# A change to a kernel

A Trainium2 kernel in raw Bass for eight cores. Each change is traced through the code before it is run; then its result is given, and at the end why.

## The inputs

From the reference program:

~~~python
kernel_name = 'mk_macaron_d1_jaxref_r8_21c69f'
_drawn_inputs = setup_inputs
def setup_inputs(seed: int=0):
    np.random.seed(seed)
    _w = jnp.asarray
    def _L0_attn_setup():
        import jax, jax.numpy as jnp
        import numpy as np
        HIDDEN = 256
        HEADS = 16
        HEAD_DIM = HIDDEN // HEADS
        key = jax.random.key(seed)
        kx, kq, kk, kv, ko = jax.random.split(key, 5)
        s = 1.0 / np.sqrt(HIDDEN)
        return {'x': jax.random.normal(kx, (2, 256, HIDDEN), dtype=jnp.float32), 'Wq': jax.random.normal(kq, (HIDDEN, HIDDEN), dtype=jnp.float32) * s, 'Wk': jax.random.normal(kk, (HIDDEN, HIDDEN), dtype=jnp.float32) * s, 'Wv': jax.random.normal(kv, (HIDDEN, HIDDEN), dtype=jnp.float32) * s, 'Wo': jax.random.normal(ko, (HIDDEN, HIDDEN), dtype=jnp.float32) * s}
    _L0_attn_in = _L0_attn_setup()
    def _L0_ffn_setup():
        import jax, jax.numpy as jnp
        import numpy as np
        HID = 256
        INTER = 1024
        NEXP = 8
        TOPK = 2
        EPS = 1e-05
        def _mock_fused_moe(x, selected_experts, routing_weights, expert_weight):
            y = jnp.einsum('bsh,hd->bsd', x, expert_weight)
            scale = routing_weights.sum(axis=-1, keepdims=True)
            return y * scale
        key = jax.random.key(seed)
        ks = jax.random.split(key, 6)
        s = lambda fan_in: 1.0 / np.sqrt(fan_in)
        return {'hidden_states': jax.random.normal(ks[0], (4, 512, HID), dtype=jnp.float32), 'gate_w': jax.random.uniform(ks[1], (HID, NEXP), jnp.float32, -s(HID), s(HID)), 'up_w': jax.random.uniform(ks[2], (HID, INTER), jnp.float32, -s(HID), s(HID)), 'down_w': jax.random.uniform(ks[3], (INTER, HID), jnp.float32, -s(INTER), s(INTER)), 'expert_weight': jax.random.normal(ks[4], (HID, HID), dtype=jnp.float32), 'ln_gamma': jnp.ones((HID,), jnp.float32), 'ln_beta': jnp.zeros((HID,), jnp.float32)}
    _L0_ffn_in = _L0_ffn_setup()
    _d = {'L0_attn_x': _L0_attn_in['x'], 'L0_attn_Wq': _L0_attn_in['Wq'], 'L0_attn_Wk': _L0_attn_in['Wk'], 'L0_attn_Wv': _L0_attn_in['Wv'], 'L0_attn_Wo': _L0_attn_in['Wo'], 'L0_ffn_gate_w': _L0_ffn_in['gate_w'], 'L0_ffn_up_w': _L0_ffn_in['up_w'], 'L0_ffn_down_w': _L0_ffn_in['down_w'], 'L0_ffn_expert_weight': _L0_ffn_in['expert_weight'], 'L0_ffn_ln_gamma': _L0_ffn_in['ln_gamma'], 'L0_ffn_ln_beta': _L0_ffn_in['ln_beta']}
    _x0 = _d['L0_attn_x']
    _d['L0_attn_x'] = jax.random.normal(jax.random.fold_in(jax.random.key(seed), 1), (1, 2048, 256), dtype=_x0.dtype)
    del _x0
    return _d
def setup_inputs(seed=0):
    import zlib
    import numpy as np
    out = dict(_drawn_inputs(seed))
    spreads = {'L0_ffn_ln_gamma': (1.0, 0.2), 'L0_ffn_ln_beta': (0.0, 0.1)}
    factors = {}
    for name, (base, spread) in spreads.items():
        noise = np.random.default_rng([zlib.crc32(name.encode()), seed]).standard_normal(out[name].shape)
        drawn = base * np.exp(spread * noise) if base else spread * noise
        out[name] = jnp.asarray(drawn.astype(out[name].dtype))
    for name, factor in factors.items():
        out[name] = (out[name] * factor).astype(out[name].dtype)
    return out
~~~

## The kernel

This version passes the check below. Parts that the changes do not touch are left out, as marked.

~~~python
from contextlib import ExitStack
from concourse import mybir
F32 = mybir.dt.float32
F32R = mybir.dt.float32r
BF16 = mybir.dt.bfloat16
ALU = mybir.AluOpType
ACT = mybir.ActivationFunctionType
AX = mybir.AxisListType
CORES = 8
P = 128
S = 2048
D = 256
I = 1024
E = 8
H = 16
DH = D // H
KC = D // P
IC = I // P
CH = 512
NC = S // CH
TC = CH // P
NT = S // P
OWN = S // CORES
OT = OWN // P
HALF = P * CORES
OTHERS = CORES - 1
TILES = HALF // P
HOME = {(0, 0): 0, (2, 0): 1}
G = 4
NG = H // G
YW = D + E
PARTS = 6 * DH
NSH = 3
NPR = 4
EPS = 1e-5
LOWEST = -3.0e38
SCALE = float(DH) ** -0.5
KB = 1024
OWNC = NC
TURN_AFTER = 3
TURN_B = 5
T1_AFTER = H + G + TURN_AFTER + 1
LAG = 3
def tiles_of(c):
    return TC if c < NC else OT
def first_query(t, kt):
    n = kt - TILES * t
    return 0 if n < 1 else P * (n - 1) // OTHERS // 2 * 2
def last_query(t, kt):
    n = kt - TILES * t
    return P if n < 1 else (P * n - 1) // OTHERS + 1
def make_order():
    order = []
    add = order.append
# ... lines 55 to 69 left out
        for at, g in turns:
# ... lines 71 to 74 left out
    def feed(rows, n, kind):
        while n > 0 and rows:
            step, t, *what = rows.pop(0)
            if step != "pause":
                add((kind, *what) if step == "max" else (step, t, *what))
            n -= step in ("max", "pause")
            while rows and rows[0][0] not in ("max", "pause"):
                add(rows.pop(0))
# ... lines 83 to 101 left out
    def statistics(kind, c):
        for j in range(tiles_of(c) if kind == "a" else TC):
            add(("stats", kind, c, j))
        add(("mean", kind, c))
    def normal_rows(kind, c):
        add(("root", kind, c))
        add(("rows", kind, c))
# ... lines 109 to 232 left out
ORDER, STEPS = make_order()
def numbered(*kinds):
    found = [e for e in ORDER if e[0] in kinds]
    return {e: n for n, e in enumerate(found)}
TURN = numbered("turn")
LN = {e[1:3]: n for e, n in numbered("mean").items()}
UP_RING = numbered("up", "k", "max0")
Y_RING = numbered("down", "v")
SHARED = {e: n for n, e in enumerate(e for e in ORDER if e[0] in ("q", "mturn", "accT", "attT", "proj")
                                     or e[0] == "turn" and e[3] == 0)}
MOE_RING = numbered("moe", "max0m", "s")
MAX0 = numbered("max0", "max0m")
MAX1 = numbered("max1")
MTURN = numbered("mturn")
GROUP_END = {(t, g): n + 1 for n, (t, g, kt) in enumerate(STEPS)}
def build(nc, x_in, need_col, need_row, wqT, wkT, wvT, woT, gate_w, up_w, down_w, expert_w, gamma, beta, out):
    def at(name, kb, shape, dt):
        return nc.alloc_sbuf_tensor_at(name, shape, dt, offset=16512 + int(kb * KB))
    with ExitStack() as ctx:
        def sem(name):
            return ctx.enter_context(nc.semaphore(name))
# ... lines 254 to 258 left out
        def tiny(name, shape, dt=F32):
            nonlocal small
            size = 4 if dt == F32 else 2
            for k in shape[1:]:
                size *= k
            t = at(name, small / KB, shape, dt)
            small += -(-size // 32) * 32
            return t
# ... lines 267 to 278 left out
        scratch = tiny("scratch", [P, 1])
        route = tiny("route", [P, 2])
        mxp = tiny("mxp", [P, OT, H, OT])
        mcol = tiny("mcol", [P, OT, H])
        inv = tiny("inv", [P, G])
        mneg = tiny("mneg", [P, G])
        mrest = tiny("mrest", [P, G])
        m_parts = tiny("m_parts", [P, NSH, G], BF16)
        assert small <= 7.9375 * KB
        WU, WD, WG = KC * I, IC * D, KC * YW
        wall = at("wall", 7.9375, [P, 2 * (WU + WD + WG)], F32R)
        wu = [wall[:, k * WU:(k + 1) * WU].rearrange("p (c n) -> p c n", c=KC) for k in range(2)]
        o = 2 * WU
        wd = [wall[:, o + k * WD:o + (k + 1) * WD].rearrange("p (c n) -> p c n", c=IC) for k in range(2)]
        o += 2 * WD
        wg = [wall[:, o + k * WG:o + (k + 1) * WG].rearrange("p (c n) -> p c n", c=KC) for k in range(2)]
        x = at("x", 44.0625, [P, 2, TC, D], F32)
        xn = at("xn", 52.0625, [P, TC, D], F32)
        xT = [[at(f"xT{b}{k}", 56.0625 + 8 * b + 4 * k, [P, KC, CH], F32R) for k in range(2)] for b in range(2)]
        hT = [at(f"hT{k}", 72.0625 + 16 * k, [P, IC, CH], F32R) for k in range(2)]
        K_late = [at(f"K{2 + k}", 72.0625 + 16 * k, [P, H, CH], BF16) for k in range(2)]
        relu = at("relu", 104.0625, [P, 2, CH], F32)
        sq = at("sq", 108.0625, [P, 2, CH], F32)
        pr = at("pr", 104.0625, [P, NPR, G, P], F32)
        moe = at("moe", 112.0625, [P, 2, D], F32)
        y = at("y", 114.0625, [P, 2, D], F32)
        yh = at("yh", 116.0625, [P, 2, D], F32)
        wp = [[at(f"wp{m}{k}", 118.0625 + 4 * m + 2 * k, [P, KC, D], F32R) for k in range(2)] for m in range(3)]
        parts = at("parts", 130.0625, [P, 2, 3, CH], BF16)
        rest = at("rest", 136.0625, [P, 2, CH], F32)
        K_early = [at(f"K{k}", 140.0625 + 16 * k, [P, H, CH], BF16) for k in range(2)]
        raw_u = at("raw_u", 140.0625, [P, KC, I], F32)
        raw_d = at("raw_d", 148.0625, [P, IC, D], F32)
        raw_g = at("raw_g", 156.0625, [P, KC, YW], F32)
        raw_w = at("raw_w", 158.1875, [P, 3, KC, D], F32)
        hT_own = [at(f"hT_own{k}", 140.0625 + 8 * k, [P, IC, OWN], F32R) for k in range(2)]
        V = at("V", 172.0625, [P, NT, H, DH + 1], F32)
        Q = at("Q", 189.0625, [P, OT, H, P], BF16)
        x_own = at("x_own", 197.0625, [P, OT, D], F32)
        ahead = at("ahead", 199.0625, [P, TILES, P], BF16)
        queries = at("queries", 201.0625, [P, P], F32)
        q_parts = at("q_parts", 202.0625, [P, 3, KC, P], BF16)
        q_rest = at("q_rest", 203.5625, [P, KC, P], F32)
        wo = at("wo", 52.0625, [P, KC, D], F32)
        sums = at("sums", 204.5625, [P, G, P], F32)
# ... lines 324 to 328 left out
        K = K_early + K_late
        ps = ctx.enter_context(nc.psum_tensor("ps", [P, 8, CH], F32))
        k_parts_d = nc.dram_tensor("k_parts_d", (KC, 3, P, S), BF16).ap()
        q_parts_d = nc.dram_tensor("q_parts_d", (KC, 3, P, OWN), BF16).ap()
        tile_loaded = [sem(f"tile_loaded{k}") for k in range(TC)]
        x_loaded = [sem(f"x_loaded{c}") for c in range(NC)]
        wu_loaded, wu2_loaded, wd_loaded, wg_loaded = (sem(n) for n in ("wu_loaded", "wu2_loaded", "wd_loaded", "wg_loaded"))
        wp_loaded, wo_loaded, gb_loaded, need_loaded = (sem(n) for n in ("wp_loaded", "wo_loaded", "gb_loaded", "need_loaded"))
        consts_ready, iota_ready, masks_ready = sem("consts_ready"), sem("iota_ready"), sem("masks_ready")
        w_hi, w_lo, gb_ready, eps_ready, act_own = (sem(n) for n in ("w_hi", "w_lo", "gb_ready", "eps_ready", "act_own"))
        ones_ready, v_ones, q_cleared = sem("ones_ready"), sem("v_ones"), sem("q_cleared")
        dve, pool = sem("dve"), sem("pool")
        stats_done, mv_ready, sd_ready, xn_ready = (sem(n) for n in ("stats_done", "mv_ready", "sd_ready", "xn_ready"))
        turned, xT_hi, xT_lo = (sem(n) for n in ("turned", "xT_hi", "xT_lo"))
        up_done, relu_done, sq_done, hi_done, lo_done = (sem(n) for n in ("up_done", "relu_done", "sq_done", "hi_done", "lo_done"))
        moe_done, y_done, route_ready, moe_scaled, y_summed = (
            sem(n) for n in ("moe_done", "y_done", "route_ready", "moe_scaled", "y_summed"))
        mv2_ready, sd2_ready, yh_ready, x_beta, x_done = (sem(n) for n in ("mv2_ready", "sd2_ready", "yh_ready", "x_beta", "x_done"))
        out_stored = sem("out_stored")
        pj_done, part_h, rest_done, part_m, part_l = (sem(n) for n in ("pj_done", "part_h", "rest_done", "part_m", "part_l"))
        vj_done, v_done = sem("vj_done"), sem("v_done")
        parts_stored = [sem(f"parts_stored{w}") for w in range(KC)]
        q_parts_stored = sem("q_parts_stored")
        k_stacked = [sem(f"k_stacked{c}") for c in range(NC)]
# ... lines 353 to 363 left out
        proj_done, x2_ready = sem("proj_done"), sem("x2_ready")
        def x_tile(c, j):
            if c == OWNC:
                return x_own[:, j]
            if (c, j) in HOME:
                return x_own[:, HOME[c, j]]
            return x[:, c % 2, j]
        def chunk_of(v):
            return min(v // TC, OWNC), v - TC * min(v // TC, OWNC)
        def width(c):
            return P * tiles_of(c)
        def hidden(c):
            return hT_own if c == OWNC else hT
        def diagonal(e):
            t, g, kt = STEPS[e]
            return kt >= CORES * t
        SPLIT_FFN = 3 + TC
        STACK = 16 * 3 * KC
        def shared_free(event):
            n = SHARED[event]
            if not n:
                return None
            kind, *what = next(e for e, m in SHARED.items() if m == n - 1)
            if kind == "turn":
                return xT_lo, TURN[(kind, *what)] + 1
            if kind == "q":
                return q_rest_done, what[0] + 1
            if kind == "mturn":
                return mrow_ready, MTURN[(kind, *what)] + 1
            if kind == "accT":
                return att_ready, NG * what[0] + what[1] + 1
            if kind == "attT":
                return attT_ready, what[0] + 1
            return x2_ready, what[0] + 1
        def ring_of(event):
            return MOE_RING if event in MOE_RING else UP_RING
        def bank_of(event):
            return 6 + MOE_RING[event] % 2 if event in MOE_RING else 2 + UP_RING[event] % 2
        def ring_free(ring, event):
            n = ring[event]
            if n < 2:
# ... lines 405 to 421 left out
        def _(sp):
            def load_rows(c):
                first = 1 if (c, 0) in HOME else 0
                if first:
                    sp.dma_start(x_tile(c, 0), x_in[c * CH:c * CH + P, :]).then_inc(x_loaded[c], 16)
                sp.dma_start(x[:, c % 2, first:], x_in[c * CH + first * P:(c + 1) * CH, :].rearrange("(t p) d -> p t d", p=P)).then_inc(x_loaded[c], 16)
            for k in range(TC):
                sp.dma_start(x_tile(0, k), x_in[k * P:(k + 1) * P, :]).then_inc(tile_loaded[k], 16)
            half = I // 2
            for k, loaded in enumerate((wu_loaded, wu2_loaded)):
                sp.dma_start(raw_u[:, :, k * half:(k + 1) * half],
                             up_w.rearrange("(c p) n -> p c n", p=P)[:, :, k * half:(k + 1) * half]).then_inc(loaded, 16)
            sp.dma_start(raw_g[:, :, 0:D], expert_w.rearrange("(c p) n -> p c n", p=P)).then_inc(wg_loaded, 16)
            sp.dma_start(raw_g[:, :, D:YW], gate_w.rearrange("(c p) n -> p c n", p=P)).then_inc(wg_loaded, 16)
            sp.dma_start(raw_d[:], down_w.rearrange("(c p) n -> p c n", p=P)).then_inc(wd_loaded, 16)
            load_rows(1)
            sp.dma_start(gam[:], gamma.rearrange("(a d) -> a d", a=1).broadcast_to([P, D])).then_inc(gb_loaded, 16)
            sp.dma_start(bet[:], beta.rearrange("(a d) -> a d", a=1).broadcast_to([P, D])).then_inc(gb_loaded, 16)
            for m, w in enumerate((wqT, wkT, wvT)):
                sp.dma_start(raw_w[:, m], w.rearrange("(c p) n -> p c n", p=P)).then_inc(wp_loaded, 16)
            sp.dma_start(need[:], need_col).then_inc(need_loaded, 16)
            sp.dma_start(mask[:], need_row.rearrange("(a k) -> a k", a=1).broadcast_to([P, HALF])).then_inc(need_loaded, 16)
            def ones_rows(c):
                sp.wait_ge(ones_ready, 2)
                sp.dma_start(K[c][PARTS:P], ones[:].rearrange("r (a s) -> r a s", a=1).broadcast_to([P - PARTS, H, CH])).then_inc(ones_loaded[c], 16)
            def stack(dst, first, src, repeat, done):
                r = first
                for part in range(3):
                    n = 3 - part
                    if repeat:
                        rows = src[part:part + 1].broadcast_to([n, *src.shape[1:]])
                    else:
                        rows = src[0:n].rearrange("a (d h) s -> (a d) h s", h=H)
                    sp.dma_start(dst[r:r + n * DH // KC], rows).then_inc(done, 16)
                    r += n * DH // KC
            for event in ORDER:
                kind, *what = event
                if kind == "rows" and what[0] == "b":
                    c = what[1]
                    if c + 2 < NC:
                        sp.wait_ge(xn_ready, LN[("b", c)] + 1)
                        load_rows(c + 2)
                elif kind == "k2":
                    c, w = what
                    if w == 0:
                        if c == 0:
                            sp.wait_ge(w_hi, SPLIT_FFN + 3)
                            sp.wait_ge(w_lo, SPLIT_FFN + 3)
                        if c >= 2:
                            sp.wait_ge(y_done, NT)
# ... lines 472 to 507 left out
        def _(gp):
            count = [0]
            def link(ins):
                count[0] += 1
                ins.then_inc(pool, 1)
                gp.wait_ge(pool, count[0])
            link(nc.gpsimd.memset(ident[:], 0.0))
            nc.gpsimd.affine_select(out=ident[:], in_=ident[:], compare_op=ALU.not_equal, fill=1.0, base=0,
                                    pattern=[[-1, P]], channel_multiplier=1).then_inc(consts_ready, 1)
            nc.gpsimd.iota(query_row[:], [[1, 1]], base=0, channel_multiplier=1,
                           allow_small_or_imprecise_dtypes=True).then_inc(iota_ready, 1)
            nc.gpsimd.iota(queries[:], [[1, P]], base=0, channel_multiplier=0,
                           allow_small_or_imprecise_dtypes=True).then_inc(iota_ready, 1)
            nc.gpsimd.memset(V[:, :, :, DH:DH + 1], 1.0).then_inc(v_ones, 1)
            def beta(v):
                c, j = chunk_of(v)
                gp.wait_ge(gb_ready, 2)
                nc.gpsimd.tensor_tensor(x_tile(c, j), x_tile(c, j), bet[:], ALU.add).then_inc(x_beta, 1)
            for event in ORDER:
                kind, *what = event
                if kind == "up":
                    c, i = what
                    u = IC * c + i
                    gp.wait_ge(relu_done, u + 1)
                    if u >= 2:
                        gp.wait_ge(lo_done, u - 1)
                    r = relu[:, u % 2, 0:width(c)]
                    nc.gpsimd.tensor_tensor(sq[:, u % 2, 0:width(c)], r, r, ALU.mult).then_inc(sq_done, 1)
                elif kind == "moe":
                    beta(what[0])
                elif kind == "k2":
                    n = KC * what[0] + what[1]
                    gp.wait_ge(part_m, n + 1)
                    nc.gpsimd.tensor_tensor(parts[:, n % 2, 2], rest[:, n % 2], parts[:, n % 2, 1], ALU.subtract).then_inc(part_l, 1)
                elif kind == "q2":
                    gp.wait_ge(q_part_m, what[0] + 1)
                    nc.gpsimd.tensor_tensor(q_parts[:, 2], q_rest[:], q_parts[:, 1], ALU.subtract).then_inc(q_part_l, 1)
                elif kind == "top":
                    t, g = what
                    n = NG * t + g
                    gp.wait_ge(top_ready, n + 1)
                    if n:
                        gp.wait_ge(top_turned, n)
                    link(nc.gpsimd.tensor_scalar(mneg[:], mcol[:, t, G * g:G * g + G], -1.0, None, ALU.mult))
                    link(nc.gpsimd.tensor_copy(m_parts[:, 0], mneg[:]))
                    link(nc.gpsimd.tensor_tensor(mrest[:], mneg[:], m_parts[:, 0], ALU.subtract))
                    link(nc.gpsimd.tensor_copy(m_parts[:, 1], mrest[:]))
                    nc.gpsimd.tensor_tensor(m_parts[:, 2], mrest[:], m_parts[:, 1], ALU.subtract).then_inc(m_parts_ready, 1)
        @block.scalar
        def _(act):
            def weight_hi(dst, src, loaded, n):
                act.wait_ge(loaded, n)
                nc.scalar.copy(dst, src).then_inc(w_hi, 1)
            def square(c, u):
                act.wait_ge(relu_done, u + 1)
                if u % IC == 0 and c:
                    act.wait_ge(y_done, TC * c)
                nc.scalar.activation(hidden(c)[0][:, u % IC], relu[:, u % 2, 0:width(c)], ACT.Square).then_inc(hi_done, 1)
            def root(ln, n):
                act.wait_ge(mv_ready, ln + 1)
                nc.scalar.activation(sd[:, 0:n], mv[:, 0:n, 1], ACT.Sqrt, bias=eps_t[:, 0:1]).then_inc(sd_ready, 1)
            def turned_hi(event):
                c, h = event[2:]
                n = TURN[event]
                act.wait_ge(turned, n + 1)
                nc.scalar.copy(xT[c % 2][0][:, :, OWN * h:OWN * h + OWN], ps[:, event[3], :].rearrange("p (k n) -> p k n", k=KC)).then_inc(xT_hi, 1)
            act.wait_ge(eps_ready, 1)
            nc.scalar.activation(scratch[:], eps_t[:], ACT.Sqrt).then_inc(act_own, 1)
            for event in ORDER:
# ... lines 577 to 587 left out
                elif kind == "root":
                    root(LN[tuple(what)], tiles_of(what[1]) if what[0] == "a" else TC)
                elif kind == "turn":
                    turned_hi(event)
                elif kind == "up":
                    c, i = what
                    u = IC * c + i
                    if c == 0 and i == 2:
                        weight_hi(wg[0], raw_g[:], wg_loaded, 32)
                    if c == 0 and 3 <= i < 3 + TC:
                        part = slice(IC // TC * (i - 3), IC // TC * (i - 2))
                        weight_hi(wd[0][:, part], raw_d[:, part], wd_loaded, 16)
                    act.wait_ge(up_done, u + 1)
                    if u >= 2:
                        act.wait_ge(sq_done, u - 1)
                        act.wait_ge(hi_done, u - 1)
                    if c == OWNC and i == 0:
                        act.wait_ge(pv_done, len(STEPS))
                    nc.scalar.activation(relu[:, u % 2, 0:width(c)], ps[:, bank_of(event), 0:width(c)], ACT.Relu).then_inc(relu_done, 1)
                    if i:
                        square(c, u - 1)
                    if i == IC - 1:
                        square(c, u)
                elif kind == "moe":
                    v = what[0]
                    act.wait_ge(route_ready, v + 1)
                    if v >= 2:
                        act.wait_ge(y_summed, v - 1)
                    nc.scalar.mul(moe[:, v % 2], ps[:, bank_of(event), 0:D], route[:, v % 2:v % 2 + 1]).then_inc(moe_scaled, 1)
                elif kind == "root2":
                    v = what[0]
                    act.wait_ge(mv2_ready, v + 1)
                    nc.scalar.activation(sd2[:, v % 2:v % 2 + 1], mv2[:, v % 2, 1:2], ACT.Sqrt, bias=eps_t[:, 0:1]).then_inc(sd2_ready, 1)
                elif kind == "k":
                    c, w = what
                    n = KC * c + w
                    act.wait_ge(pj_done, n + 1)
                    if c:
                        act.wait_ge(parts_stored[w], 16 * c)
                    nc.scalar.copy(parts[:, n % 2, 0], ps[:, bank_of(event), :]).then_inc(part_h, 1)
                elif kind == "k2":
                    n = KC * what[0] + what[1]
                    act.wait_ge(rest_done, n + 1)
                    nc.scalar.copy(parts[:, n % 2, 1], rest[:, n % 2]).then_inc(part_m, 1)
                elif kind == "v":
                    c, j = what
                    t = TC * c + j
                    act.wait_ge(vj_done, t + 1)
                    if t == 0:
                        act.wait_ge(v_ones, 1)
                    nc.scalar.copy(V[:, t, :, 0:DH], ps[:, 4 + Y_RING[event] % 2, 0:D].rearrange("p (h d) -> p h d", h=H)).then_inc(v_done, 1)
                elif kind == "q":
                    t = what[0]
                    act.wait_ge(q_done, t + 1)
                    if t:
                        act.wait_ge(q_parts_stored, 16 * KC * t)
                    nc.scalar.copy(q_parts[:, 0], ps[:, 0, 0:KC * P].rearrange("p (k n) -> p k n", k=KC)).then_inc(q_part_h, 1)
                elif kind == "q2":
                    act.wait_ge(q_rest_done, what[0] + 1)
                    nc.scalar.copy(q_parts[:, 1], q_rest[:]).then_inc(q_part_m, 1)
                elif kind == "s":
                    e = what[0]
                    t, g, kt = STEPS[e]
                    q0 = first_query(t, kt)
                    act.wait_ge(qk_done, e + 1)
                    if e == 0:
                        act.wait_ge(lo_done, IC * NC)
                    if e >= NPR:
                        act.wait_ge(pv_done, e - NPR + 1)
                    nc.scalar.activation(pr[:, e % NPR, :, q0:P], ps[:, bank_of(event), :].rearrange("p (j q) -> p j q", j=G)[:, :, q0:P],
                                         ACT.Exp, scale=SCALE).then_inc(exp_done, 1)
                elif kind == "acc":
                    t, g = what
                    act.wait_ge(pv_done, GROUP_END[(t, g)])
                    if (t, g) == (0, 0):
                        for loaded in ones_loaded:
                            act.wait_ge(loaded, 16)
                    if t:
                        act.wait_ge(acc_turned, NG * (t - 1) + g + 1)
                    nc.scalar.copy(sums[:, g], ps[:, 1, g * P:(g + 1) * P]).then_inc(acc_out, 1)
                elif kind == "attT":
                    t = what[0]
                    act.wait_ge(att_turned, t + 1)
                    if t:
                        act.wait_ge(proj_done, t)
                    nc.scalar.copy(attT[:], ps[:, 0, 0:KC * P].rearrange("p (k n) -> p k n", k=KC)).then_inc(attT_ready, 1)
        @block.vector
        def _(v_):
            count = [0]
            def link(ins):
                count[0] += 1
                ins.then_inc(dve, 1)
                v_.wait_ge(dve, count[0])
            def weight_lo(dst, src, hi, n):
                v_.wait_ge(w_hi, n)
                nc.vector.tensor_tensor(dst, src, hi.bitcast(F32), ALU.subtract).then_inc(w_lo, 1)
            stats_count = [0]
            def ln_stats(part, c, j):
                if part == "b":
                    v_.wait_ge(x_done, TC * c + j + 1)
                elif c == OWNC:
                    v_.wait_ge(x2_ready, j + 1)
                elif c == 0:
                    v_.wait_ge(tile_loaded[j], 16)
                else:
                    v_.wait_ge(x_loaded[c], 32 if (c, 0) in HOME else 16)
                stats_count[0] += 1
                nc.vector.bn_stats(stat[:, j], x_tile(c, j)).then_inc(stats_done, 1)
            def ln_mean(part, c):
                v_.wait_ge(stats_done, stats_count[0])
                for j in range(tiles_of(c)):
                    last = nc.vector.bn_aggr(mv[:, j], stat[:, j])
                last.then_inc(mv_ready, 1)
            def ln_rows(part, c):
                ln = LN[(part, c)]
                v_.wait_ge(sd_ready, ln + 1)
                n = tiles_of(c)
                link(nc.vector.reciprocal(rs[:, 0:n], sd[:, 0:n]))
                if ln:
                    v_.wait_ge(turned, 2 * ln)
                if c == OWNC:
                    v_.wait_ge(proj_done, OT)
                for j in range(n):
                    last = nc.vector.tensor_scalar(xn[:, j], x_tile(c, j), mv[:, j, 0:1], rs[:, j:j + 1], ALU.subtract, ALU.mult)
                last.then_inc(xn_ready, 1)
            def turned_lo(event):
                c, h = event[2:]
                v_.wait_ge(xT_hi, TURN[event] + 1)
                n = slice(OWN * h, OWN * h + OWN)
                nc.vector.tensor_tensor(xT[c % 2][1][:, :, n], ps[:, event[3], :].rearrange("p (k n) -> p k n", k=KC),
                                        xT[c % 2][0][:, :, n].bitcast(F32), ALU.subtract).then_inc(xT_lo, 1)
            def hidden_lo(c, u):
                v_.wait_ge(hi_done, u + 1)
                v_.wait_ge(sq_done, u + 1)
                nc.vector.tensor_tensor(hidden(c)[1][:, u % IC], sq[:, u % 2, 0:width(c)], hidden(c)[0][:, u % IC].bitcast(F32),
                                        ALU.subtract).then_inc(lo_done, 1)
            def masked_max(scores, first, w, dst):
                return nc.vector.tensor_tensor_reduce(scores, scores, mask[:, first:first + w], 1.0, LOWEST, ALU.add, ALU.max, dst)
            nc.vector.memset(eps_t[:], EPS).then_inc(eps_ready, 1)
            for event in ORDER:
                kind, *what = event
                if kind == "split":
                    cols = slice(what[0] * I // 2, (what[0] + 1) * I // 2)
                    weight_lo(wu[1][:, :, cols], raw_u[:, :, cols], wu[0][:, :, cols], what[0] + 1)
                    if what[0]:
# ... lines 733 to 744 left out
                elif kind == "rows":
                    ln_rows(*what)
                elif kind == "turn":
                    turned_lo(event)
                elif kind == "up":
                    c, i = what
                    u = IC * c + i
                    if c == 0 and i == 2:
                        weight_lo(wg[1], raw_g[:], wg[0], 3)
                    if c == 0 and 3 <= i < 3 + TC:
                        part = slice(IC // TC * (i - 3), IC // TC * (i - 2))
                        weight_lo(wd[1][:, part], raw_d[:, part], wd[0][:, part], 4 + i - 3)
                    if i:
                        hidden_lo(c, u - 1)
                    if i == IC - 1:
                        hidden_lo(c, u)
                    if c == 0 and i == 3:
                        v_.wait_ge(gb_loaded, 32)
                        nc.vector.tensor_scalar(gam[:], gam[:], 0.5, None, ALU.mult).then_inc(gb_ready, 1)
                        nc.vector.tensor_scalar(bet[:], bet[:], 0.5, None, ALU.mult).then_inc(gb_ready, 1)
                    if c == 0 and i == 5:
                        v_.wait_ge(need_loaded, 32)
                        v_.wait_ge(iota_ready, 2)
                        nc.vector.tensor_scalar(mask[:], mask[:], query_row[:, 0:1], LOWEST, ALU.is_gt, ALU.mult).then_inc(masks_ready, 1)
                        for n in range(TILES):
                            q0, q1 = first_query(0, n), last_query(0, n)
                            nc.vector.tensor_scalar(ahead[:, n, q0:q1], queries[:, q0:q1], need[:, n:n + 1], LOWEST,
                                                    ALU.is_lt, ALU.mult).then_inc(masks_ready, 1)
                        nc.vector.tensor_copy(ident16[:], ident[:]).then_inc(masks_ready, 1)
                elif kind == "moe":
# ... lines 775 to 779 left out
                elif kind == "down":
# ... lines 781 to 783 left out
                    v_.wait_ge(y_done, v + 1)
                    nc.vector.tensor_tensor(y[:, k], ps[:, 4 + Y_RING[event] % 2, 0:D], moe[:, k], ALU.add).then_inc(y_summed, 1)
                    v_.wait_ge(y_summed, v + 1)
                    link(nc.vector.bn_stats(stat2[:], y[:, k]))
# ... lines 788 to 790 left out
                    if v >= 2:
                        v_.wait_ge(x_done, v - 1)
                    nc.vector.scalar_tensor_tensor(yh[:, k], y[:, k], mv2[:, k, 0:1], gam[:], ALU.subtract, ALU.mult).then_inc(yh_ready, 1)
                elif kind == "norm":
                    v = what[0]
# ... lines 796 to 801 left out
                    xt = x_tile(c, j)
                    nc.vector.scalar_tensor_tensor(xt, yh[:, k], rs2[:, k:k + 1], xt, ALU.mult, ALU.add).then_inc(x_done, 1)
                elif kind == "k":
                    n = KC * what[0] + what[1]
                    v_.wait_ge(part_h, n + 1)
                    if n >= 2:
                        v_.wait_ge(part_l, n - 1)
                    nc.vector.tensor_tensor(rest[:, n % 2], ps[:, bank_of(event), :], parts[:, n % 2, 0], ALU.subtract).then_inc(rest_done, 1)
                elif kind == "q":
                    t = what[0]
# ... lines 812 to 814 left out
                    nc.vector.tensor_tensor(q_rest[:], ps[:, 0, 0:KC * P].rearrange("p (k n) -> p k n", k=KC), q_parts[:, 0],
                                            ALU.subtract).then_inc(q_rest_done, 1)
                elif kind in ("max0", "max0m"):
                    h, s = what
                    v_.wait_ge(max0_full, MAX0[event] + 1)
                    if MAX0[event] == 0:
                        v_.wait_ge(masks_ready, 2 + TILES)
                    masked_max(ps[:, bank_of(event), :], CH * s, CH, mxp[:, 0, h, s:s + 1]).then_inc(max0_free, 1)
                elif kind == "max1":
                    h, s = what
# ... lines 825 to 863 left out
        def _(pe):
            def wait(what):
                if what:
                    pe.wait_ge(*what)
            def turn(event):
                part, c, h = event[1:]
                pe.wait_ge(xn_ready, LN[(part, c)] + 1)
                bank = event[3]
                if bank == 0:
                    wait(shared_free(event))
                elif TURN[event] > 1:
                    pe.wait_ge(xT_lo, TURN[event] - 1)
                for j in range(OT):
                    for k in range(KC):
                        mm = nc.tensor.transpose(ps[:, bank, k * OWN + P * j:k * OWN + P * j + P], xn[:, OT * h + j, P * k:P * k + P], ident[:])
                mm.then_inc(turned, 1)
            def product(dst, lhs, rhs, chunks):
                n = 0
                for k in chunks:
                    for a, b in ((0, 0), (0, 1), (1, 0)):
                        mm = nc.tensor.matmul(dst, lhs(a, k), rhs(b, k), start=(n == 0), stop=(n == 3 * len(chunks) - 1))
                        n += 1
                return mm
            def turned_rows(c):
                n = TURN[("turn", "a", c, tiles_of(c) // OT - 1)] + 1
                pe.wait_ge(xT_hi, n)
                pe.wait_ge(xT_lo, n)
            def normed_rows(c):
                n = TURN[("turn", "b", c, 1)] + 1
                pe.wait_ge(xT_hi, n)
                pe.wait_ge(xT_lo, n)
            pe.wait_ge(consts_ready, 1)
            for event in ORDER:
# ... lines 897 to 902 left out
                elif kind == "up":
# ... lines 904 to 907 left out
                    if c == 0 and i % 4 == 0:
                        pe.wait_ge(w_hi, 1 + i // 4)
                        pe.wait_ge(w_lo, 1 + i // 4)
                    if c == OWNC and i < 2:
                        pe.wait_ge(max1_free, len(MAX1))
                    wait(ring_free(UP_RING, event))
                    xt = xT[c % 2]
                    product(ps[:, bank_of(event), 0:width(c)], lambda a, k: wu[a][:, k, P * i:P * i + P],
                            lambda b, k: xt[b][:, k, 0:width(c)], range(KC)).then_inc(up_done, 1)
                elif kind == "moe":
                    v = what[0]
                    c, j = chunk_of(v)
                    xt = xT[c % 2]
                    if v == 0:
                        pe.wait_ge(w_hi, 3)
                        pe.wait_ge(w_lo, 3)
                    wait(ring_free(MOE_RING, event))
                    product(ps[:, bank_of(event), 0:YW], lambda a, k: xt[a][:, k, P * j:P * j + P], lambda b, k: wg[b][:, k, :],
                            range(KC)).then_inc(moe_done, 1)
                elif kind in ("down0", "down"):
                    v = what[0]
                    c, j = chunk_of(v)
                    ring = ("down", v)
                    if kind == "down0":
                        wait(ring_free(Y_RING, ring))
                    hid = hidden(c)
                    for i in range(IC // 2) if kind == "down0" else range(IC // 2, IC):
                        if j == 0:
                            pe.wait_ge(lo_done, IC * c + i + 1)
                        if v == 0:
                            pe.wait_ge(w_hi, 4 + i * TC // IC)
                            pe.wait_ge(w_lo, 4 + i * TC // IC)
                        for m, (a, b) in enumerate(((0, 0), (0, 1), (1, 0))):
                            mm = nc.tensor.matmul(ps[:, 4 + Y_RING[ring] % 2, 0:D], hid[a][:, i, P * j:P * j + P], wd[b][:, i, :],
                                                  start=(i == 0 and m == 0), stop=(i == IC - 1 and m == 2))
                    if kind == "down":
                        mm.then_inc(y_done, 1)
                elif kind == "k":
                    c, w = what
                    if w == 0:
                        normed_rows(c)
                    if (c, w) == (0, 0):
                        pe.wait_ge(w_hi, SPLIT_FFN + 3)
                        pe.wait_ge(w_lo, SPLIT_FFN + 3)
                    wait(ring_free(UP_RING, event))
                    xt = xT[c % 2]
                    product(ps[:, bank_of(event), :], lambda a, k: wp[1][a][:, k, P * w:P * w + P], lambda b, k: xt[b][:, k, :],
                            range(KC)).then_inc(pj_done, 1)
                elif kind == "v":
                    c, j = what
                    wait(ring_free(Y_RING, event))
                    xt = xT[c % 2]
                    product(ps[:, 4 + Y_RING[event] % 2, 0:D], lambda a, k: xt[a][:, k, P * j:P * j + P], lambda b, k: wp[2][b][:, k, :],
                            range(KC)).then_inc(vj_done, 1)
                elif kind == "q":
# ... lines 963 to 965 left out
                    if t == 0:
                        pe.wait_ge(w_hi, SPLIT_FFN + 3)
                        pe.wait_ge(w_lo, SPLIT_FFN + 3)
                    wait(shared_free(event))
                    xt = xT[c % 2]
                    for w in range(KC):
                        mm = product(ps[:, 0, P * w:P * w + P], lambda a, k: wp[0][a][:, k, P * w:P * w + P],
                                     lambda b, k: xt[b][:, k, 0:P], range(KC))
                    mm.then_inc(q_done, 1)
                elif kind in ("max0", "max0m"):
                    h, s = what
# ... lines 977 to 982 left out
                    wait(ring_free(ring_of(event), event))
                    nc.tensor.matmul(ps[:, bank_of(event), :], Q[:, 0, h, :], K[s][:, h, :], start=True, stop=True).then_inc(max0_full, 1)
                elif kind == "max1":
                    h, s = what
                    n = MAX1[event]
                    if n == 0:
                        pe.wait_ge(q_stacked[1], STACK)
                        pe.wait_ge(rest_done, KC * NC)
                        pe.wait_ge(max0_free, len(MAX0))
                        pe.wait_ge(v_done, NT)
# ... lines 993 to 998 left out
                    for c in range(2):
                        mm = nc.tensor.matmul(ps[:, 2 + 2 * (n % 2) + c, :], Q[:, 1, h, :], K[2 * s + c][:, h, :], start=True, stop=True)
                    mm.then_inc(max1_full, 1)
                elif kind == "mturn":
                    t, g = what
# ... lines 1004 to 1063 left out
def kernel(L0_attn_x, L0_attn_Wq, L0_attn_Wk, L0_attn_Wv, L0_attn_Wo, L0_ffn_gate_w, L0_ffn_up_w, L0_ffn_down_w,
# ... lines 1065 to 1068 left out
    def by_width(w):
        return np.ascontiguousarray(w.reshape(D, H, DH).transpose(0, 2, 1).reshape(D, D))
# ... lines 1071 to 1094 left out
    args = [nc.dram_tensor(f"in_{n}", a.shape, mybir.dt.from_np(a.dtype), kind="ExternalInput").ap() for n, a in ins[0].items()]
    res = nc.dram_tensor("res", (OWN, D), F32, kind="ExternalOutput").ap()
# ... lines 1097 to 1100 left out
~~~

## The check

Each version is built for the chip and then run in the instruction-level simulator with its race detector on. The run must end, and the outputs must be finite and agree with the reference within bounds. A version can fail by a data race, a semaphore race, a deadlock, NaN or inf, wrong values, a read of memory that it has not written, or a refusal by the build. The simulator fills memory that was never written with NaN and refuses most reads of bytes that still belong to an earlier tile.

## Change 1, to the kernel above

~~~diff
--- before.py
+++ after.py
@@ -285,20 +285,18 @@
         mrest = tiny("mrest", [P, G])
         m_parts = tiny("m_parts", [P, NSH, G], BF16)
         assert small <= 7.9375 * KB
-        WU, WD, WG = KC * I, IC * D, KC * YW
-        wall = at("wall", 7.9375, [P, 2 * (WU + WD + WG)], F32R)
+        WU, WG = KC * I, KC * YW
+        wall = at("wall", 7.9375, [P, 2 * (WU + WG)], F32R)
         wu = [wall[:, k * WU:(k + 1) * WU].rearrange("p (c n) -> p c n", c=KC) for k in range(2)]
         o = 2 * WU
-        wd = [wall[:, o + k * WD:o + (k + 1) * WD].rearrange("p (c n) -> p c n", c=IC) for k in range(2)]
-        o += 2 * WD
         wg = [wall[:, o + k * WG:o + (k + 1) * WG].rearrange("p (c n) -> p c n", c=KC) for k in range(2)]
+        wd = at("wd", 28.0625, [P, IC, D], F32)
         x = at("x", 44.0625, [P, 2, TC, D], F32)
         xn = at("xn", 52.0625, [P, TC, D], F32)
         xT = [[at(f"xT{b}{k}", 56.0625 + 8 * b + 4 * k, [P, KC, CH], F32R) for k in range(2)] for b in range(2)]
-        hT = [at(f"hT{k}", 72.0625 + 16 * k, [P, IC, CH], F32R) for k in range(2)]
+        hT = at("hT", 72.0625, [P, IC, CH], F32)
         K_late = [at(f"K{2 + k}", 72.0625 + 16 * k, [P, H, CH], BF16) for k in range(2)]
         relu = at("relu", 104.0625, [P, 2, CH], F32)
-        sq = at("sq", 108.0625, [P, 2, CH], F32)
         pr = at("pr", 104.0625, [P, NPR, G, P], F32)
         moe = at("moe", 112.0625, [P, 2, D], F32)
         y = at("y", 114.0625, [P, 2, D], F32)
@@ -308,10 +306,9 @@
         rest = at("rest", 136.0625, [P, 2, CH], F32)
         K_early = [at(f"K{k}", 140.0625 + 16 * k, [P, H, CH], BF16) for k in range(2)]
         raw_u = at("raw_u", 140.0625, [P, KC, I], F32)
-        raw_d = at("raw_d", 148.0625, [P, IC, D], F32)
         raw_g = at("raw_g", 156.0625, [P, KC, YW], F32)
         raw_w = at("raw_w", 158.1875, [P, 3, KC, D], F32)
-        hT_own = [at(f"hT_own{k}", 140.0625 + 8 * k, [P, IC, OWN], F32R) for k in range(2)]
+        hT_own = at("hT_own", 140.0625, [P, IC, OWN], F32)
         V = at("V", 172.0625, [P, NT, H, DH + 1], F32)
         Q = at("Q", 189.0625, [P, OT, H, P], BF16)
         x_own = at("x_own", 197.0625, [P, OT, D], F32)
@@ -340,7 +337,7 @@
         dve, pool = sem("dve"), sem("pool")
         stats_done, mv_ready, sd_ready, xn_ready = (sem(n) for n in ("stats_done", "mv_ready", "sd_ready", "xn_ready"))
         turned, xT_hi, xT_lo = (sem(n) for n in ("turned", "xT_hi", "xT_lo"))
-        up_done, relu_done, sq_done, hi_done, lo_done = (sem(n) for n in ("up_done", "relu_done", "sq_done", "hi_done", "lo_done"))
+        up_done, relu_done, hid_done = (sem(n) for n in ("up_done", "relu_done", "hid_done"))
         moe_done, y_done, route_ready, moe_scaled, y_summed = (
             sem(n) for n in ("moe_done", "y_done", "route_ready", "moe_scaled", "y_summed"))
         mv2_ready, sd2_ready, yh_ready, x_beta, x_done = (sem(n) for n in ("mv2_ready", "sd2_ready", "yh_ready", "x_beta", "x_done"))
@@ -377,7 +374,7 @@
         def diagonal(e):
             t, g, kt = STEPS[e]
             return kt >= CORES * t
-        SPLIT_FFN = 3 + TC
+        SPLIT_FFN = 3
         STACK = 16 * 3 * KC
         def shared_free(event):
             n = SHARED[event]
@@ -433,7 +430,7 @@
                              up_w.rearrange("(c p) n -> p c n", p=P)[:, :, k * half:(k + 1) * half]).then_inc(loaded, 16)
             sp.dma_start(raw_g[:, :, 0:D], expert_w.rearrange("(c p) n -> p c n", p=P)).then_inc(wg_loaded, 16)
             sp.dma_start(raw_g[:, :, D:YW], gate_w.rearrange("(c p) n -> p c n", p=P)).then_inc(wg_loaded, 16)
-            sp.dma_start(raw_d[:], down_w.rearrange("(c p) n -> p c n", p=P)).then_inc(wd_loaded, 16)
+            sp.dma_start(wd[:], down_w.rearrange("(c p) n -> p c n", p=P)).then_inc(wd_loaded, 16)
             load_rows(1)
             sp.dma_start(gam[:], gamma.rearrange("(a d) -> a d", a=1).broadcast_to([P, D])).then_inc(gb_loaded, 16)
             sp.dma_start(bet[:], beta.rearrange("(a d) -> a d", a=1).broadcast_to([P, D])).then_inc(gb_loaded, 16)
@@ -525,15 +522,7 @@
                 nc.gpsimd.tensor_tensor(x_tile(c, j), x_tile(c, j), bet[:], ALU.add).then_inc(x_beta, 1)
             for event in ORDER:
                 kind, *what = event
-                if kind == "up":
-                    c, i = what
-                    u = IC * c + i
-                    gp.wait_ge(relu_done, u + 1)
-                    if u >= 2:
-                        gp.wait_ge(lo_done, u - 1)
-                    r = relu[:, u % 2, 0:width(c)]
-                    nc.gpsimd.tensor_tensor(sq[:, u % 2, 0:width(c)], r, r, ALU.mult).then_inc(sq_done, 1)
-                elif kind == "moe":
+                if kind == "moe":
                     beta(what[0])
                 elif kind == "k2":
                     n = KC * what[0] + what[1]
@@ -562,7 +551,7 @@
                 act.wait_ge(relu_done, u + 1)
                 if u % IC == 0 and c:
                     act.wait_ge(y_done, TC * c)
-                nc.scalar.activation(hidden(c)[0][:, u % IC], relu[:, u % 2, 0:width(c)], ACT.Square).then_inc(hi_done, 1)
+                nc.scalar.activation(hidden(c)[:, u % IC], relu[:, u % 2, 0:width(c)], ACT.Square).then_inc(hid_done, 1)
             def root(ln, n):
                 act.wait_ge(mv_ready, ln + 1)
                 nc.scalar.activation(sd[:, 0:n], mv[:, 0:n, 1], ACT.Sqrt, bias=eps_t[:, 0:1]).then_inc(sd_ready, 1)
@@ -594,13 +583,9 @@
                     u = IC * c + i
                     if c == 0 and i == 2:
                         weight_hi(wg[0], raw_g[:], wg_loaded, 32)
-                    if c == 0 and 3 <= i < 3 + TC:
-                        part = slice(IC // TC * (i - 3), IC // TC * (i - 2))
-                        weight_hi(wd[0][:, part], raw_d[:, part], wd_loaded, 16)
                     act.wait_ge(up_done, u + 1)
                     if u >= 2:
-                        act.wait_ge(sq_done, u - 1)
-                        act.wait_ge(hi_done, u - 1)
+                        act.wait_ge(hid_done, u - 1)
                     if c == OWNC and i == 0:
                         act.wait_ge(pv_done, len(STEPS))
                     nc.scalar.activation(relu[:, u % 2, 0:width(c)], ps[:, bank_of(event), 0:width(c)], ACT.Relu).then_inc(relu_done, 1)
@@ -651,7 +636,7 @@
                     q0 = first_query(t, kt)
                     act.wait_ge(qk_done, e + 1)
                     if e == 0:
-                        act.wait_ge(lo_done, IC * NC)
+                        act.wait_ge(hid_done, IC * NC)
                     if e >= NPR:
                         act.wait_ge(pv_done, e - NPR + 1)
                     nc.scalar.activation(pr[:, e % NPR, :, q0:P], ps[:, bank_of(event), :].rearrange("p (j q) -> p j q", j=G)[:, :, q0:P],
@@ -716,11 +701,6 @@
                 n = slice(OWN * h, OWN * h + OWN)
                 nc.vector.tensor_tensor(xT[c % 2][1][:, :, n], ps[:, event[3], :].rearrange("p (k n) -> p k n", k=KC),
                                         xT[c % 2][0][:, :, n].bitcast(F32), ALU.subtract).then_inc(xT_lo, 1)
-            def hidden_lo(c, u):
-                v_.wait_ge(hi_done, u + 1)
-                v_.wait_ge(sq_done, u + 1)
-                nc.vector.tensor_tensor(hidden(c)[1][:, u % IC], sq[:, u % 2, 0:width(c)], hidden(c)[0][:, u % IC].bitcast(F32),
-                                        ALU.subtract).then_inc(lo_done, 1)
             def masked_max(scores, first, w, dst):
                 return nc.vector.tensor_tensor_reduce(scores, scores, mask[:, first:first + w], 1.0, LOWEST, ALU.add, ALU.max, dst)
             nc.vector.memset(eps_t[:], EPS).then_inc(eps_ready, 1)
@@ -751,13 +731,6 @@
                     u = IC * c + i
                     if c == 0 and i == 2:
                         weight_lo(wg[1], raw_g[:], wg[0], 3)
-                    if c == 0 and 3 <= i < 3 + TC:
-                        part = slice(IC // TC * (i - 3), IC // TC * (i - 2))
-                        weight_lo(wd[1][:, part], raw_d[:, part], wd[0][:, part], 4 + i - 3)
-                    if i:
-                        hidden_lo(c, u - 1)
-                    if i == IC - 1:
-                        hidden_lo(c, u)
                     if c == 0 and i == 3:
                         v_.wait_ge(gb_loaded, 32)
                         nc.vector.tensor_scalar(gam[:], gam[:], 0.5, None, ALU.mult).then_inc(gb_ready, 1)
@@ -933,13 +906,11 @@
                     hid = hidden(c)
                     for i in range(IC // 2) if kind == "down0" else range(IC // 2, IC):
                         if j == 0:
-                            pe.wait_ge(lo_done, IC * c + i + 1)
-                        if v == 0:
-                            pe.wait_ge(w_hi, 4 + i * TC // IC)
-                            pe.wait_ge(w_lo, 4 + i * TC // IC)
-                        for m, (a, b) in enumerate(((0, 0), (0, 1), (1, 0))):
-                            mm = nc.tensor.matmul(ps[:, 4 + Y_RING[ring] % 2, 0:D], hid[a][:, i, P * j:P * j + P], wd[b][:, i, :],
-                                                  start=(i == 0 and m == 0), stop=(i == IC - 1 and m == 2))
+                            pe.wait_ge(hid_done, IC * c + i + 1)
+                        if v == 0 and i == 0:
+                            pe.wait_ge(wd_loaded, 16)
+                        mm = nc.tensor.matmul(ps[:, 4 + Y_RING[ring] % 2, 0:D], hid[:, i, P * j:P * j + P], wd[:, i, :],
+                                              start=(i == 0), stop=(i == IC - 1))
                     if kind == "down":
                         mm.then_inc(y_done, 1)
                 elif kind == "k":
~~~

### Trace

**Step 1. The hunks in order.**
- Allocation: `wall` keeps only wu and wg. `wd` becomes one F32 tensor at 28.0625. `hT` becomes one F32 tensor, and `sq` is gone.
- `raw_d` is gone and `hT_own` is one F32 tensor at 140.0625.
- Semaphores: `sq_done`, `hi_done`, `lo_done` become `hid_done`.
- `SPLIT_FFN` goes from 3 + TC to 3.
- SP: `down_w` loads directly into `wd`.
- Pool: the whole `up` branch is removed, with its waits on `relu_done` and `lo_done`. `moe` becomes the first branch.
- ACT: Square writes `hidden(c)[:, u % IC]` and increments `hid_done`. The wd splits go. The relu ring waits on `hid_done`, and `s` at e == 0 waits `hid_done` 32.
- DVE: `hidden_lo` and the wd low splits are removed.
- PE: `down` issues one F32 matmul per i, waiting on `hid_done` and `wd_loaded`.

**Step 2. Space.** `wall` holds 2·(2048 + 528) = 5152 words, or 20608 bytes = 20.125 KiB, so it ends at 28.0625. `wd` takes 8·256·4 = 8 KiB, ending at 36.0625, below `x` at 44.0625. `hT` covers 72.0625 to 88.0625, and `hT_own` covers 140.0625 to 148.0625. Nothing new overlaps.

**Step 3. Does the down matmul read written bytes of a legal type?** `wd` is written by one DMA, `.then_inc(wd_loaded, 16)`, and PE has `if v == 0 and i == 0: pe.wait_ge(wd_loaded, 16)`. Later matmuls follow in PE's program order. Both operands are F32, and each output is 256 fp32 columns within one bank. `start=(i == 0)` and `stop=(i == IC - 1)` bracket the group across down0 and down. This closes.

**Step 4. Is the relu ring still guarded?** At u = 0 and 1 there is no earlier occupant. At u = 2, `act.wait_ge(hid_done, 1)` means Square 0, the only remaining reader of slot 0, is finished. At u = 39 it waits 38, covering Square 37 on slot 1. Square u itself waits `relu_done, u + 1`. Pool's read of relu is gone, so no second reader needs a wait. Closed.

**Step 5. Is `hT` reuse guarded?** For c = 1, i = 0 the line `act.wait_ge(y_done, TC * c)` waits 4, so every down matmul of chunk 0 is finished. PE's wait for c = 4, i = 7 is `hid_done` 40, and 5·8 Squares supply exactly 40. `pr` overlays relu (104.0625 to 108.0625) and the former sq; `act.wait_ge(hid_done, IC * NC)` is 32, which is all relu reads of the four main chunks. K2 and K3 still wait `y_done, NT`. For `hT_own`, `act.wait_ge(pv_done, len(STEPS))` precedes the first relu of OWNC, hence its first Square. Closed.

**Step 6. Do the weight counts agree?** The increments on `w_hi` are two for wu, then one for wg (DVE waits 3 for it), then three for wp, giving 6. `SPLIT_FFN + 3` is 6. The wp split itself lies in left-out lines, so its use of the constant cannot be confirmed here. Nothing printed contradicts 6.

**Step 7. What went with Pool's removed branch?** The removed lines were:
`gp.wait_ge(relu_done, u + 1)`
`if u >= 2: gp.wait_ge(lo_done, u - 1)`
They fed sq, but they also stood on Pool's queue in front of `beta`. The remaining lines are:
`gp.wait_ge(gb_ready, 2)`
`nc.gpsimd.tensor_tensor(x_tile(c, j), x_tile(c, j), bet[:], ALU.add)`
So `beta` reads and writes an x tile. Which line now holds it back until that tile has been loaded and normalised?

**Step 8. First trips, v = 0 to 3.** `gb_ready` reaches 2 on DVE in the event up (0, 3). Chunk 0's normalised rows feed xT, which the up matmuls read, so DVE has already executed `ln_rows("a", 0)`. The increments come from DVE after those reads, and the Trainium skill's PSUM page calls the Vector queue strict FIFO. The reads of chunk 0's x tiles by bn_stats and the xn tensor_scalar are therefore ordered before `beta`. Chunk 0 closes.

**Step 9. Middle trip, v = 8.** `gb_ready` is already 2, so its wait passes at once. Chunk 2 shares the `x[:, 0]` buffer with chunk 0, and its tile 0 is x_own[:, 1]. `beta` has no wait on `x_loaded[2]`, `xn_ready` or `relu_done`. The only other possible hold is an earlier Pool event, such as k2 waiting on `part_m`. Whether a k2 lies before this moe, and after the rows of chunk 2, depends on the left-out part of `make_order`. The middle trips are exposed but not settled.

**Step 10. Last trip, v = 16 and 17, where the order does not need guessing.** `chunk_of(17)` gives (4, 1), so `x_tile` is `x_own[:, 1]`. Pool's remaining kinds are moe, k2, q2 and top. Of these, the latest possible hold before v = 17 is `top` (1, 3), with `gp.wait_ge(top_ready, 8)` and `top_turned` 7, ending in `m_parts_ready`. Could that top be late enough to imply the attention result is in x_own? It prepares the negated row maximum in bf16 parts for the group's softmax. That has to come before the group's exp, its PV products, its normalisation and the projection. The residual result in x_own is signalled by `x2_ready`, which `ln_stats` awaits for c == OWNC: `v_.wait_ge(x2_ready, j + 1)`. So every Pool event ahead of `beta(17)` precedes the projection for t = 1.

**Step 11. Does anything else order `beta(17)` after the residual and normalisation?** DVE reads `x_tile(4, 1)` in bn_stats after `x2_ready` 2, and again in `ln_rows` after `proj_done` 2. Pool waits on neither `x2_ready`, `xn_ready` nor `relu_done`. In the old code Pool waited `relu_done` up to 40 in the OWNC ups, which depends on up_done, xT, xn and so on those reads. With that chain gone, DVE's reads of x_own[:, 1] and Pool's write have no edge in either direction. `x_beta` orders only Pool before a later consumer, and nothing printed makes the OWNC statistics wait on it. The Trainium skill's overview states that engines run in parallel and synchronise only through semaphores, so this is an unordered conflict on SBUF.

**Step 12. Weighing.** Arithmetic, space, the relu and hT rings and the weight counts hold. The fault is the lost wait: `beta` can add `bet` into x_own before the last layer norm has read it, and possibly into earlier chunks' tiles during their loads. Early adds would also alter the normalised values, but the race detector meets the unordered pair regardless of timing. No wait cycle appears in the printed lines. The forecast is a data race on the x tiles between Pool's `beta` and DVE's layer-norm reads, or the loads.

Verdict before the run: it fails with a data race (chance of passing: 4 in 100).

### Result

The version failed with a data race.

~~~text
RaceCondition: Single-core race (core 0)
READ(x_own_105) without proper synchronization with prior op WRITE(x_own_105) which is Pool instruction #78, but this READ is only synchronized with Pool instructions through #76.
Prior Instruction I-397 :  PL TensorTensor wait:S[gb_ready]>=2 out=[dt.float32@x_own_105_set+256:[[512, 128], [1, 256]]] in=[dt.float32@x_own_105_set+256:[[512, 128], [1, 256]], dt.float32@bet_52_set:[[256, 128], [1, 256]]] op=AluOpType.add  update:S[x_beta]++1
Current Instruction I-1958 : DVE TensorTensor wait:S[x_done]>=16 out=[dt.float32@x_own_105_set+256:[[512, 128], [1, 256]]] in=[dt.float32@ps_set:[[4096, 128], [1, 256]], dt.float32@x_own_105_set+256:[[512, 128], [1, 256]]] op=AluOpType.add  update:S[x2_ready]++1
~~~

## Trying a fix

Steps 10 and 11 found it: Pool's `TensorTensor` on `x_own_105` at +256 waits only `gb_ready`. The message pairs it with DVE's residual add, before `x2_ready`. `beta` must wait for `xn_ready` of its own chunk, ordered after load, residual, statistics and row reads alike.

~~~diff
--- before.py
+++ after.py
@@ -520,4 +520,5 @@
                 c, j = chunk_of(v)
                 gp.wait_ge(gb_ready, 2)
+                gp.wait_ge(xn_ready, LN[("a", c)] + 1)
                 nc.gpsimd.tensor_tensor(x_tile(c, j), x_tile(c, j), bet[:], ALU.add).then_inc(x_beta, 1)
             for event in ORDER:
~~~

`xn_ready` rises on the last row operation of each `ln_rows`, after DVE has waited for the load or `x2_ready` and read the tile. PE's `turn` uses the same count, `LN + 1`, so 16 and 17 are covered too. The new risk is a deadlock if a `moe` preceded its chunk's `rows`, which is unlikely because its product reads xT. Another ordering that ran through the removed sq chain could still show in the closing chunk. Chance of passing: 88 in 100.

The patched version passed the check.

The run confirms that the added wait removes the reported race and that no deadlock or second fault follows in the simulator; the patched version was not run on a chip. It cures the fault and keeps the whole change. It gives up only letting `beta` start on one tile while later tiles of its chunk are still being normalised. Where `moe` stands relative to its chunk's `rows` lies in the left-out part of `make_order`, so the absence of a deadlock rests on the run and not on printed lines.

## Why change 1 failed

The overview page of the Trainium skill gives the rule: engines run in parallel unless a semaphore orders them. Before change 1, `gp.wait_ge(relu_done, u + 1)` in Pool's `up` branch tied Pool to matmuls that had consumed the normalised rows; how the up events stand to moe is left out. A chip could lose one of two overlapping updates, or normalise rows that already contain beta; this was not run.

The trace in hindsight. Steps 7, 10 and 11 decided it. Step 11 lists bn_stats and `ln_rows` as DVE's reads; the run met an earlier one, the residual addition, left open by the same missing wait. Step 10 is false in "every Pool event ahead of `beta(17)` precedes the projection for t = 1": `beta(16)` is ahead too, and waits only for `gb_ready` 2. The finding survives this. The counts in steps 2, 4, 5 and 6 (20608 bytes; 38, 40 and 32; 6) recount correctly. Step 9 rested on the left-out `make_order`; in the patched version the added wait holds chunk 2's betas behind its normalisation. Step 6's use of `SPLIT_FFN` for wp was unseen.

To carry over. When a branch is removed from an engine's event loop because its product is no longer needed, check which later instructions on that queue its waits were holding back, here an in-place add into a tile that another engine still updates and normalises.
